# A change to a kernel

A Trainium2 kernel in Tile for eight cores. Each change is traced through the code before it is run; then its result is given, and at the end why.

## The reference

~~~python
import numpy as np
import jax
import jax.numpy as jnp
def _softmax(x, axis=-1):
    return jax.nn.softmax(x, axis=axis)
def _gelu(x):
    return jax.nn.gelu(x, approximate=True)
def _silu(x):
    return jax.nn.silu(x)
def _sigmoid(x):
    return jax.nn.sigmoid(x)
def _layernorm(x, axis=-1, eps=1e-05):
    m = jnp.mean(x, axis=axis, keepdims=True)
    v = jnp.var(x, axis=axis, keepdims=True)
    return (x - m) / jnp.sqrt(v + eps)
def _scatter_add(tgt, idx, src, axis=0):
    return tgt.at[idx].add(src)
def _segment_sum(src, seg, n):
    return jax.ops.segment_sum(src, seg, n)
kernel_name = 'mk_adj_resnorm_d2_adj_r2_8fed75'
def setup_float32(seed: int=0):
    np.random.seed(seed)
    _w = jnp.asarray
    def _rec_inputs():
        import jax
        import jax.numpy as jnp
        _gk = jax.random.key(0)
        x = -0.0005207 + 1.001 * jax.random.normal(jax.random.fold_in(_gk, 1), (8192, 128), jnp.float32)
        _a = jax.random.bernoulli(jax.random.fold_in(_gk, 2), 0.000976562, (8192, 8192))
        _a = jnp.logical_or(_a, jnp.eye(8192, dtype=bool))
        _af = _a.astype(jnp.float32)
        _af = _af * jax.random.uniform(jax.random.fold_in(_gk, 3), (8192, 8192), jnp.float32, 0.05, 1)
        adj = _af
        return (x, adj)
    x, adj = _rec_inputs()
    def _L0_gnn_setup():
        import jax, jax.numpy as jnp
        import numpy as np
        IN_DIM = 128
        OUT_DIM = 128
        N = 8192
        key = jax.random.key(0)
        k_x, k_adj, k_w, k_b = jax.random.split(key, 4)
        x = jax.random.normal(k_x, (N, IN_DIM), dtype=jnp.float32)
        adj = jax.random.uniform(k_adj, (N, N), dtype=jnp.float32)
        bound = 1.0 / np.sqrt(2 * IN_DIM)
        W = jax.random.uniform(k_w, (OUT_DIM, 2 * IN_DIM), dtype=jnp.float32, minval=-bound, maxval=bound)
        b = jax.random.uniform(k_b, (OUT_DIM,), dtype=jnp.float32, minval=-bound, maxval=bound)
        return {'x': x, 'adj': adj, 'W': W, 'b': b}
    _L0_gnn_all = _L0_gnn_setup()
    _L0_gnn_in = {k: v for k, v in _L0_gnn_all.items() if k in ('W', 'b')}
    del _L0_gnn_all
    def _L1_gnn_setup():
        import jax, jax.numpy as jnp
        import numpy as np
        ALPHA = 0.1
        N, F = (8192, 128)
        key = jax.random.key(0)
        k1, k2, k3 = jax.random.split(key, 3)
        x = jax.random.normal(k1, (N, F), dtype=jnp.float32)
        adj = jax.random.uniform(k2, (N, N), dtype=jnp.float32)
        h = jax.random.normal(k3, (N, F), dtype=jnp.float32)
        return {'x': x, 'adj': adj, 'h': h}
    _L1_gnn_all = _L1_gnn_setup()
    _L1_gnn_in = {k: v for k, v in _L1_gnn_all.items() if k in ('h',)}
    del _L1_gnn_all
    return {'x': x, 'adj': adj, 'L0_gnn_W': _L0_gnn_in['W'], 'L0_gnn_b': _L0_gnn_in['b'], 'L1_gnn_h': _L1_gnn_in['h']}
def reference_float32(x, adj, L0_gnn_W, L0_gnn_b, L1_gnn_h):
    import jax
    import jax.numpy as jnp
    def _L0_gnn_ref(x, adj, W, b):
        import jax, jax.numpy as jnp
        import numpy as np
        IN_DIM = 128
        OUT_DIM = 128
        N = 8192
        h_N = jnp.matmul(adj, x)
        h_cat = jnp.concatenate([x, h_N], axis=-1)
        out = jnp.maximum(jnp.einsum('nd,od->no', h_cat, W) + b, 0.0)
        return out
    def _L1_gnn_ref(x, adj, h):
        import jax, jax.numpy as jnp
        import numpy as np
        ALPHA = 0.1
        N, F = (8192, 128)
        return (1.0 - ALPHA) * (adj @ x) + ALPHA * h
    x = _layernorm(x + _L0_gnn_ref(x, adj, L0_gnn_W, L0_gnn_b), axis=-1)
    x = _layernorm(x + _L1_gnn_ref(x, adj, L1_gnn_h), axis=-1)
    return x
_drawn_inputs = setup_float32
def setup_float32(seed=0):
    import zlib
    import numpy as np
    out = dict(_drawn_inputs(seed))
    spreads = {}
    factors = {}
    for name, (base, spread) in spreads.items():
        noise = np.random.default_rng([zlib.crc32(name.encode()), seed]).standard_normal(out[name].shape)
        drawn = base * np.exp(spread * noise) if base else spread * noise
        out[name] = jnp.asarray(drawn.astype(out[name].dtype))
    for name, factor in factors.items():
        out[name] = (out[name] * factor).astype(out[name].dtype)
    return out
def setup_inputs():
    return {k: jnp.asarray(v).astype(jnp.bfloat16) for k, v in setup_float32(0).items()}
def reference(**inputs):
    out = reference_float32(**{k: v.astype(jnp.float32) for k, v in inputs.items()})
    return jax.tree.map(lambda v: v.astype(jnp.bfloat16), out)
~~~

## The kernel

This version passes the check below.

~~~python
from collections import deque
from concourse import bass, mybir
from concourse.masks import make_identity
FP = mybir.dt.float32
BF = mybir.dt.bfloat16
ALU = mybir.AluOpType
ACT = mybir.ActivationFunctionType
ENG = mybir.EngineType
GROUPS = [list(range(8))]
EPS = 1e-5
NQ = 8
FG = ((0, 1), (2, 3), (4, 5), (6,), (7,))
BANK = ((0, 0), (0, 1), (1, 0), (1, 1), (2, 0), (2, 1), (1, 2), (3, 0))
FGOF = {q: g for g, qs in enumerate(FG) for q in qs}
HN = 6
PREFETCH = 3
MM = 0.066
X1_WAIT, X1_LAST = 5.6, 3.8
def pace():
    t, ts = 3.5, []
    for n in range(4 * NQ):
        if n:
            t += 3.2 if n < 4 else 1.55
            if n > 4 and n % 4 == 0:
                t += 1.1 if n == 9 else 0.95
            if n == 28:
                t += 0.8
        ts.append(t)
    return ts
def input_shard_spec():
    return {
        "adj": (("core_a", "core_b"), None),
        "L1_gnn_h": (("core_a", "core_b"), None),
    }
def place(b, k):
    return 6 * b + k if k < 6 else 2 * k + b
def kernel(tc, ins, outs):
    nc = tc.nc
    x, adj, W, b, h = (ins[k] for k in ("x", "adj", "L0_gnn_W", "L0_gnn_b", "L1_gnn_h"))
    out = outs[0]
    pid = nc.sync.partition_id()
    blk = pid // 2
    half = pid % 2
    apid = nc.scalar.partition_id()
    with (
        tc.sbuf_pool(name="const", bufs=1) as cpool,
        tc.sbuf_pool(name="wk", bufs=2) as wk,
        tc.psum_pool(name="pacc", bufs=1) as pacc,
        tc.manual_schedule(engines={ENG.PE, ENG.DVE, ENG.Activation, ENG.SP, ENG.Pool}),
    ):
        idb = cpool.tile([128, 128], BF, name="idb")
        make_identity(nc, idb[:])
        ones = cpool.tile([1, 128], BF, name="ones")
        nc.gpsimd.memset(ones[:], 1.0)
        epst = cpool.tile([128, 1], FP, name="epst")
        nc.gpsimd.memset(epst[:], EPS)
        eps2 = cpool.tile([128, 1], FP, name="eps2")
        nc.gpsimd.memset(eps2[:], EPS / 0.81)
        seven = cpool.tile([128, 8], FP, name="seven")
        nc.gpsimd.memset(seven[:], 1.0)
        warm = cpool.tile([128, 1], FP, name="warm")
        nc.scalar.activation(warm[:], seven[:, bass.ds(apid, 1)], ACT.Abs_reciprocal_sqrt, bias=epst[:])
        wsb = cpool.tile([128, 256], BF, name="wsb")
        bsb = cpool.tile([1, 128], BF, name="bsb")
        xown = cpool.tile([128, 8, 128], BF, name="xown")
        wT = cpool.tile([128, 2, 128], BF, name="wT")
        xT = cpool.tile([128, 8, 128], BF, name="xT", tag="xT")
        adjT = [cpool.tile([128, 32, 128], FP, name=f"adjT{q}") for q in range(NQ)]
        x1all = [cpool.tile([128, 8, 128], BF, name=f"x1all{q}") for q in range(NQ)]
        x1t = cpool.tile([128, 8, 128], FP, name="x1t")
        adjv = adj[:, :].rearrange("(p s) (a g m) -> s a g p m", p=128, a=4, g=4)
        xv = x[:, :].rearrange("(a p k) d -> a p k d", a=4, k=16)
        hv = h[:, :].rearrange("(p s) d -> p s d", s=16)
        def ln_stats(y, n):
            st = wk.tile([128, n, 6], FP, name=f"st{n}")
            mv = wk.tile([128, n, 2], FP, name=f"mv{n}")
            for k in range(n):
                nc.vector.bn_stats(st[:, k, :], y[:, k, :])
            for k in range(n):
                nc.vector.bn_aggr(mv[:, k, :], st[:, k, :])
            return mv
        def ln_norm_pool(y, mv, dst, n):
            rs = wk.tile([128, n, 1], FP, name=f"rs{n}")
            nc.scalar.activation(rs[:], mv[:, :, 1:2], ACT.Abs_reciprocal_sqrt, bias=epst[:])
            for k in range(n):
                nc.gpsimd.tensor_scalar(dst[:, k, :], y[:, k, :], mv[:, k, 0:1], rs[:, k, :], ALU.subtract, ALU.mult)
        def ln_norm(y, mv, dst, n, eps=None):
            rs = wk.tile([128, n, 1], FP, name=f"rs{n}")
            nc.scalar.activation(rs[:], mv[:, :, 1:2], ACT.Abs_reciprocal_sqrt, bias=(eps or epst)[:])
            for k in range(n):
                nc.vector.tensor_scalar(dst[:, k, :], y[:, k, :], mv[:, k, 0:1], rs[:, k, :], ALU.subtract, ALU.mult)
        acc = [pacc.tile([128, 4, 128], FP, name=f"acc{i}") for i in range(4)]
        def blockT(q, a, kk):
            return adjT[q][:, a * 8 + kk // 2, :].bitcast(BF).rearrange("p (i e) -> p e i", e=2)[:, kk % 2, :]
        wps = [pacc.tile([128, 4, 128], FP, name=f"wp{i}") for i in range(2)]
        todo = sorted(((rc, kc, a) for rc in range(NQ) for kc in range(NQ) for a in range(4)),
                      key=lambda u: (FGOF[u[0]], u[1], u[0], u[2]))
        started, laid, avail = set(), set(), {}
        clk = {"pe": 0.0}
        def l1_mm(rc, kc, a):
            bank, i = BANK[rc]
            for r in (2 * a, 2 * a + 1):
                nc.tensor.matmul(acc[bank][:, i, :], lhsT=blockT(rc, a, place(r % 2, kc)),
                                 rhs=x1all[kc][:, r, :], start=bank not in started and rc != 7,
                                 stop=(kc == NQ - 1 and r == 7), skip_group_check=True)
                started.add(bank)
            clk["pe"] += 2 * MM
        def l1_until(t, most=1000):
            while clk["pe"] < t and most:
                most -= 1
                u = next((u for u in todo if (u[0], u[2]) in laid and clk["pe"] >= avail.get(u[1], 1e9)), None)
                if u is None:
                    nxt = min((v for v in avail.values() if v > clk["pe"]), default=t)
                    clk["pe"] = min(t, nxt)
                else:
                    todo.remove(u)
                    l1_mm(*u)
        st8 = {}
        def send(cc, i, dst, mine):
            inc = cc.remote_dma_broadcast_einops(dst, mine, remote_sem=cc.sems[i], repeat="R p f -> S p R f")
            cc.wait_inc(cc.sems[i], inc, acquire=[dst])
        def epi_a(q):
            y = wk.tile([128, 1, 128], FP, name="y1")
            nc.vector.scalar_tensor_tensor(y[:, 0, :], wps[q // 4][:, q % 4, :], 0.0, xown[:, q, :], ALU.max, ALU.add)
            st8["ln"] = (y, ln_stats(y, 1))
        def epi_b(q):
            x1 = wk.tile([128, 1, 128], BF, name="x1")
            ln_norm(*st8["ln"], x1, 1)
            send(st8["cc"], q, x1all[q][:], x1[:, 0, :])
            if q < HN:
                nc.gpsimd.tensor_copy(x1t[:, q, :], x1[:, 0, :])
            else:
                nc.gpsimd.tensor_add(x1t[:, q, :], x1t[:, q, :], x1[:, 0, :])
        ov = out[:, :].rearrange("(a p s) d -> p a (s d)", a=4, s=16)
        ogs = [cpool.tile([128, 8, len(qs), 128], BF, name=f"og{g}") for g, qs in enumerate(FG)]
        def leave(g, o):
            n, k0 = len(FG[g]), FG[g][0]
            og = ogs[g]
            send(st8["cc"], NQ + g, og[:].rearrange("p r k d -> p r (k d)"), o[:].rearrange("p k d -> p (k d)"))
            if n == 1:
                s = place(0, k0)
                nc.sync.dma_start(out=ov[:, :, s * 128:(s + 2) * 128], in_=og[:].rearrange("p (a b) k d -> p a (b k d)", b=2))
                return
            for bb in range(2):
                s = place(bb, k0)
                nc.sync.dma_start(out=ov[:, :, s * 128:(s + n) * 128],
                                  in_=og[:].rearrange("p (a b) k d -> b p a (k d)", b=2)[bb])
        with (
            tc.sbuf_pool(name="xp", bufs=1) as xpool,
            tc.sbuf_pool(name="nat", bufs=4) as npool,
            tc.collective(replica_groups=GROUPS, shared_outs=[t[:] for t in (*x1all, *ogs)], sems=NQ + len(FG)) as cc,
        ):
            st8["cc"] = cc
            nats = deque()
            def load_x(a):
                nc.sync.dma_start(out=xall[:, a].rearrange("p k d -> p (k d)"),
                                  in_=xv[a].rearrange("p k d -> p (k d)"))
            def load(n, held=False):
                if n >= 4 * NQ:
                    return
                q, a = n // 4, n % 4
                if n < 4:
                    load_x(n)
                nt = npool.tile([128, 4, 512], BF, name="nat")
                if held:
                    nc.gpsimd.memset(nt[0:1, 0, 0:2], 0.0)
                nc.sync.dma_start(
                    out=nt[:],
                    in_=adjv[bass.ds(place(half, q), 1), a].rearrange("b g (c v) m -> (b g) c v m", v=4))
                nats.append(nt)
                if n == 2:
                    nc.sync.dma_start(out=wsb[:], in_=W[:, :])
                    nc.sync.dma_start(out=bsb[:], in_=b[:].unsqueeze(0))
                if n == 27:
                    hsb = st8["hsb"] = cpool.tile([128, 8, 128], BF, name="hsb", tag="xT")
                    nc.sync.dma_start(out=hsb[:, 0:6, :], in_=hv[:, bass.ds(place(half, 0), 6), :])
                    nc.sync.dma_start(out=hsb[:, 6:8, :],
                                      in_=hv.rearrange("p (k b) d -> b p k d", b=2)[bass.ds(half, 1), :, 6:8, :]
                                      .rearrange("b p k d -> (b p) k d"))
            xall = xpool.tile([128, 4, 16, 128], BF, name="xall")
            for n in range(PREFETCH):
                load(n)
            ts = pace()
            nc.tensor.matmul(acc[3][:, 0, :], lhsT=idb[:], rhs=idb[:], start=True, stop=True)
            later, soon = {}, {}
            for n in range(4 * NQ):
                q, a = n // 4, n % 4
                if a == 0:
                    hps = pacc.tile([128, 128], FP, name="hps", tag="hps", bufs=2)
                if not (n > 4 and n % 4 == 1):
                    load(n + PREFETCH)
                nt = nats.popleft()
                for i in range(0, 8, 4):
                    if i:
                        for act in soon.pop(n, ()):
                            act()
                        if n > 4 and n % 4 == 1:
                            load(n + PREFETCH, held=True)
                    nc.vector.transpose(
                        adjT[q][:, a * 8 + i:a * 8 + i + 4, :].rearrange("p s (t v) -> p v s t", v=4),
                        nt[:].bitcast(FP).rearrange("p v (t s) -> p v s t", s=8)[:, :, i:i + 4])
                l1_until(ts[n])
                if n == 3:
                    for gg in range(2):
                        px = acc[gg][:].rearrange("p k d -> p (k d)").bitcast(BF).rearrange("p (k d) -> p k d", k=8)
                        for k in range(4):
                            nc.tensor.transpose(px[:, k, :], xown[:, gg * 4 + k, :], idb[:])
                        nc.scalar.copy(xT[:, gg * 4:(gg + 1) * 4, :], px[:, 0:4, :])
                for kk in range(16):
                    nc.tensor.matmul(hps[:], lhsT=xall[:, a, kk, :], rhs=blockT(q, a, kk),
                                     start=(a == 0 and kk == 0), stop=(a == 3 and kk == 15))
                clk["pe"] = max(clk["pe"], ts[n]) + 16 * MM
                laid.add((q, a))
                if n == 2:
                    xf = xall[:].rearrange("p a s d -> p (a s) d")
                    row0 = apid // 2 * 16
                    nc.scalar.copy(xown[:, 0:6, :], xf[:, bass.ds(row0 + place(apid % 2, 0), 6), :])
                    for k in (6, 7):
                        nc.scalar.copy(xown[:, k, :], xf[:, bass.ds(row0 + place(apid % 2, k), 1), :].rearrange("p s d -> p (s d)"))
                    pw = acc[2][:].rearrange("p k d -> p (k d)").bitcast(BF).rearrange("p (k d) -> p k d", k=8)
                    for k in range(2):
                        nc.tensor.transpose(pw[:, k, :], wsb[:, k * 128:(k + 1) * 128], idb[:])
                    nc.scalar.copy(wT[:], pw[:, 0:2, :])
                if n == 28:
                    hsb = st8["hsb"]
                    nc.vector.scalar_tensor_tensor(x1t[:, 0:HN, :], hsb[:, 0:HN, :], 0.1, x1t[:, 0:HN, :],
                                                   ALU.mult, ALU.add)
                    nc.scalar.mul(x1t[:, HN:, :], hsb[:, HN:, :], 0.1)
                for act in later.pop(n, ()):
                    act()
                ks = {3: (0,), 4: (1, 2, 3), 9: (4, 5, 6, 7)}.get(n, ())
                for k in ks:
                    nc.tensor.matmul(wps[k // 4][:, k % 4, :], lhsT=ones[:], rhs=bsb[:], start=k % 4 == 0, stop=False,
                                     skip_group_check=True)
                for k in ks:
                    nc.tensor.matmul(wps[k // 4][:, k % 4, :], lhsT=xT[:, k, :], rhs=wT[:, 0, :], start=False,
                                     stop=False, skip_group_check=True)
                if a == 3:
                    hT = wk.tile([128, 128], BF, name="hT")
                    nc.scalar.copy(hT[:], hps[:])
                    l1_until(clk["pe"] + 0.55)
                    nc.tensor.matmul(wps[q // 4][:, q % 4, :], lhsT=hT[:], rhs=wT[:, 1, :],
                                     start=False, stop=True, skip_group_check=True)
                    clk["pe"] += 0.1
                    avail[q] = clk["pe"] + (X1_WAIT - 0.3 * (q == 0) if q < NQ - 1 else X1_LAST)
                    later[n + 1] = [lambda q=q: epi_a(q)]
                    soon[n + 2] = [lambda q=q: epi_b(q)]
            for acts in (later, soon):
                for act in sum(acts.values(), []):
                    act()
            l1_until(avail[NQ - 1])
            nc.scalar.mul(acc[3][:, 0, :], x1t[:, 7, :], 1 / 0.9)
            for g, qs in enumerate(FG):
                n, k0 = len(qs), qs[0]
                for u in [u for u in todo if u[0] in qs]:
                    l1_mm(*u)
                if g == len(FG) - 1:
                    y = acc[3][:, 0:1, :]
                    mv = ln_stats(y, 1)
                    o = wk.tile([128, 1, 128], BF, name="o1")
                    ln_norm(y, mv, o, 1, eps2)
                    leave(g, o)
                    continue
                y = wk.tile([128, n, 128], FP, name=f"y{n}")
                nc.vector.scalar_tensor_tensor(y[:], acc[BANK[k0][0]][:, BANK[k0][1]:BANK[k0][1] + n, :], 0.9, x1t[:, k0:k0 + n, :],
                                               ALU.mult, ALU.add)
                mv = ln_stats(y, n)
                o = wk.tile([128, n, 128], BF, name=f"o{n}")
                ln_norm(y, mv, o, n)
                leave(g, o)
~~~

## The check

Each version is built for the chip and then run in the instruction-level simulator with its race detector on. The run must end, and the outputs must be finite and agree with the reference within bounds. A version can fail by a data race, a semaphore race, a deadlock, NaN or inf, wrong values, a read of memory that it has not written, or a refusal by the build. The simulator fills memory that was never written with NaN and refuses most reads of bytes that still belong to an earlier tile. Tile gives a tile its slot at its first write; tiles of one tag take their slots in the order in which the code first writes them, while other ready work may be reordered; a deadlock over slots is found when the kernel is built.

## Change 1, to the kernel above

~~~diff
--- before.py
+++ after.py
@@ -15,7 +15,7 @@
 HN = 6
 PREFETCH = 3
 MM = 0.066
-X1_WAIT, X1_LAST = 5.6, 3.8
+X1_WAIT, X1_LAST = 5.3, 3.8
 def pace():
     t, ts = 3.5, []
     for n in range(4 * NQ):
@@ -194,7 +194,7 @@
                     if i:
                         for act in soon.pop(n, ()):
                             act()
-                        if n > 4 and n % 4 == 1:
+                        if n > 4 and n % 4 == 0:
                             load(n + PREFETCH, held=True)
                     nc.vector.transpose(
                         adjT[q][:, a * 8 + i:a * 8 + i + 4, :].rearrange("p s (t v) -> p v s t", v=4),
~~~

### Trace

1. The diff by hunk.
 - Hunk 1: `X1_WAIT` 5.6 to 5.3. It feeds `avail[q]`, hence where `l1_until` places `l1_mm` (reads `x1all`, writes banks `acc`). No size changes.
 - Hunk 2: the inner guard of `load(n + PREFETCH, held=True)` goes from `n % 4 == 1` to `n % 4 == 0`. It touches the tag `nat` (4 slots), the deque `nats`, a Pool memset, and through `n == 27` the tile `hsb` (tag `xT`, one slot).

2. Hunk 1: can a matmul now be traced before its `x1all[kc]` is written? For q=1, n=7: `avail` is at least ts[7] + 1.056 + 0.55 + 0.1 + 5.3 = ts[7] + 7.0. `epi_b(1)` is traced in trip 9, before that trip's `l1_until(ts[9])`, and ts[9] = ts[7] + 0.95 + 1.55·2 = +4.05 or a little more. Trip 8 ends near ts[7] + 3.6. For q=0 the value is ts[3] + 6.7, while `epi_b(0)` comes in trip 5 at ts[3] + 3.1. The send and its `wait_inc(..., acquire=[dst])` therefore precede every reader in the code.

3. Can an rc=7 matmul now come before the seed `nc.scalar.mul(acc[3]...)`? Groups are sorted, so rc=7 is picked only once every available unit of rc 0 to 6 is gone. Idle PE time from about trip 8 is some 18 us, plus 3.8 us at the end: about 22/0.132 = 167 units. Units of rc 0..6 with kc 0..6 number 7·7·4 = 196. At trips 29 and 30, kc 0..5 offers 168 units against roughly 130 issued. The seed still comes first. Starts of banks 0 to 2 follow the first unit traced, whichever it is, so their flags adapt.

4. Hunk 2, calls per trip. The outer line is unchanged: `if not (n > 4 and n % 4 == 1): load(n + PREFETCH)`.
 - Before the loop: 0, 1, 2. Trips 0..4: 3, 4, 5, 6, 7 (trip 4 fails `n > 4` for the inner call).
 - Trip 5: outer skipped, inner guard false. `load(8)` never happens.
 - Trips 6, 7: 9, 10. Trip 8: outer 11, inner 11 again. Trip 9: none, so 12 is missing.
 - Trips 10, 11: 13, 14. Trip 12: 15 twice. Trip 28: 31 twice. Trip 29: none.

5. Does the deque run empty, or does a slot wait form a cycle? Six numbers are missing (8, 12, ..., 28) and six doubled (11, ..., 31), so 32 tiles meet 32 pops. At trip 8, positions 8, 9, 10 exist; the inner call makes position 11, in the slot of position 7, whose transposes were issued in trip 7. Four tiles, four slots. Trip 12 holds positions 12 to 15 in the same way. The held memset waits only for those finished readers, and its DMA follows it by a tracked write. No cycle.

6. `load(27)` now runs twice in trip 24: two `hsb` tiles in the one slot of `xT`. The second write needs the first tile released; the first has only its DMA writes and no later reader, because `st8["hsb"]` names the second. `xT` was last read in trip 9. Trip 28 reads the second tile, fully written (columns 0:6 and 6:8). It closes.

7. Who reads which block? Position p is popped in trip p. Position 8 holds load 9, 9 holds 10, 10 holds 11, 11 holds 11. Trip 8 has q=2, a=0, yet its tile is `adjv[place(half, 2), 1]`. It transposes into `adjT[2][:, 0:8]`, and the matmul pairs it with `xall[:, 0, kk, :]`. Trip 12 likewise takes load 13, trip 28 takes load 29. For every q from 2 to 7, column blocks 0, 1, 2, 3 of adj are replaced by 1, 2, 3, 3.

8. Is this visible numerically? Column blocks of adj are 2048 wide, sparse and random, and the identity diagonal moves against the wrong rows of x. Both `hps` and the second layer's `acc` multiply the wrong neighbours, for six of eight row tiles. The sums are of order one and enter the layer norm, so errors are of order one. Everything stays finite, as all the bytes read were written.

9. Forecast: ordering, slots and semaphores hold, while the skipped and repeated loads shift the adjacency blocks on every schedule. The run should end with finite but wrong outputs.

Verdict before the run: it gives wrong values (chance of passing: 2 in 100).

### Result

The version gave wrong values.

~~~text
AssertionError: relative error 8.792078e-01 > 2e-2
assert 0.8792077905065149 < 0.02
~~~

## Trying a fix

Steps 4 and 7 found this fault. The relative error 8.792078e-01 against 2e-2 is the shifted adjacency blocks; the inner guard of hunk 2 set it off. The outer guard still skips `n % 4 == 1`, so it must exclude the residue that the inner guard now serves.

~~~diff
--- before.py
+++ after.py
@@ -188,5 +188,5 @@
                 if a == 0:
                     hps = pacc.tile([128, 128], FP, name="hps", tag="hps", bufs=2)
-                if not (n > 4 and n % 4 == 1):
+                if not (n > 4 and n % 4 == 0):
                     load(n + PREFETCH)
                 nt = nats.popleft()
~~~

The two guards are complements again: trip 5 makes load 8, trip 8 makes load 11 once, trip 9 makes load 12, so position p holds load p. Four `nat` slots still suffice, and `load(27)` makes one `hsb` in trip 24, after the last read of `xT` in trip 9. The held memset now precedes `epi_b` on Pool but waits only for older transposes. The shorter `X1_WAIT` leaves about 167 units against 196 before any with rc=7, so a pass is likely. Chance of passing: 94 in 100.

The patched version passed the check.

The patched version passed, so the one changed guard cures the fault; it was not run on a chip. Both parts of the change stay, `X1_WAIT` at 5.3 and the held load in trips 8, 12, ..., 28, and no order is added beyond that. The patched version tested both parts together. The inner guard is another place to mend, but restoring `n % 4 == 1` there would give up the move. The 167 units in the forecast remain an estimate.

## Why change 1 failed

The deciding rule comes from the code: `nats.append(nt)` and `nats.popleft()` match tiles to trips by order alone, so each load number must be issued once and in order. Before the change both guards tested `n % 4 == 1`, one negated, so every trip called `load` exactly once. A chip would compute the same wrong sums, because the error lies in the traced program.

The trace in hindsight. The forecast was right, by the real cause: step 4 decided it and step 7 followed it to the blocks. A detail of step 8 is too broad: the diagonal of a core lies in column block `pid // 2`, so for q = 2 to 7 cores 0 and 1 lose it with block 0, and cores 6 and 7 keep it in place and gain a second copy against the wrong rows. The failing run reached the comparison, which bears out steps 5 and 6 for the simulator: neither the `nat` slots nor the doubled `hsb` formed a cycle. The patched version keeps `X1_WAIT` at 5.3 and passes, which supports the closings of steps 2 and 3.

To carry over. When a guard moves one of two complementary prefetch calls, list the load number issued in each trip and match it with the trip that pops it; an equal total of loads and pops does not show that the right tile is used.
